# Four cross-attention transformer layers with expert and quantized feed-forwards over 2048 tokens

A Trainium2 kernel in Tile, and a series of changes to it. Each change is traced through the code, then its result is given.

The kernel keeps 2048 tokens in SBUF as four groups of 512 (`xs[g]`) and runs four layers of cross-attention plus feed-forward over them. In layer 0's feed-forward a `Dispatch` per half of the tokens scatters normalized rows to a DRAM buffer sorted by expert, `run_tiles` multiplies 24 tiles per half and stores `answers`, and `fetch` and `add` gather two answers per token and add them, weighted by a gate. `pipelined` interleaves the scatters, and part of the fetches and adds, with attention, so that the half holding groups 2 and 3 is fetched and added while layer 1's attention already works on earlier groups. TensorE fills PSUM tiles, ScalarE and VectorE empty them, and Pool issues the indirect DMAs. Tile's tracked dependencies and slot releases order the data, while `issue_after` adds edges without semaphores that only shape the order of issue.

## The inputs

The reference program's inputs, by name, type and shape:

~~~text
x: float32 [2, 1024, 256]
ctx_1024: float32 [2, 77, 256]
mask_Bx1xSxS2_bk1: bool [2, 1, 1024, 77]
mask_Bx1xSxS2_ik1: int32 [2, 1, 1024, 77]
mask_BxSxS2_ik1: int32 [2, 1024, 77]
mask_BxS2_bf1: bool [2, 77]
L0_xattn_Wq: float32 [256, 256]
L0_xattn_bq: float32 [256]
L0_xattn_Wk: float32 [256, 256]
L0_xattn_bk: float32 [256]
L0_xattn_Wv: float32 [256, 256]
L0_xattn_bv: float32 [256]
L0_xattn_Wo: float32 [256, 256]
L0_xattn_bo: float32 [256]
L0_ffn_gate_w: float32 [8, 256]
L0_ffn_gate_b: float32 [8]
L0_ffn_expert_w: float32 [8, 256, 256]
L0_ffn_expert_b: float32 [8, 256]
L1_xattn_wq: float32 [256, 256]
L1_xattn_wk: float32 [256, 256]
L1_xattn_wv: float32 [256, 256]
L1_xattn_wo: float32 [256, 256]
L1_xattn_bo: float32 [256]
L1_ffn_rhs: float32 [256, 256]
L2_xattn_gamma: float32 [256]
L2_xattn_beta: float32 [256]
L2_ffn_gate_weight: float32 [8, 256]
L2_ffn_e_score_correction_bias: float32 [8]
L2_ffn_gate_proj: float32 [8, 128, 256]
L2_ffn_up_proj: float32 [8, 128, 256]
L2_ffn_down_proj: float32 [8, 256, 128]
L3_xattn_Wq: float32 [256, 1024]
L3_xattn_Wk: float32 [256, 256]
L3_xattn_Wv: float32 [256, 256]
L3_xattn_Wo: float32 [1024, 256]
L3_xattn_rel_pos_bias: float32 [16, 768]
L3_ffn_router_w: float32 [256, 8]
L3_ffn_router_b: float32 [8]
L3_ffn_w1: float32 [8, 256, 1024]
L3_ffn_b1: float32 [8, 1024]
L3_ffn_w2: float32 [8, 1024, 256]
L3_ffn_b2: float32 [8, 256]
L3_ffn_ow1: float32 [256, 1024]
L3_ffn_ob1: float32 [1024]
L3_ffn_ow2: float32 [1024, 256]
L3_ffn_ob2: float32 [256]
~~~

## The kernel

This version passes the check below. Parts that the changes do not touch are left out, as marked.

~~~python
from contextlib import ExitStack
import concourse.bass as bass
import concourse.tile as tile
from concourse import bass_isa, mybir
from concourse._compat import with_exitstack
from concourse.ap import dram_disjoint_views
F32 = mybir.dt.float32
BF16 = mybir.dt.bfloat16
U8 = mybir.dt.uint8
I32 = mybir.dt.int32
U32 = mybir.dt.uint32
AF = mybir.ActivationFunctionType
ALU = mybir.AluOpType
AX = mybir.AxisListType
PSUM = bass.MemoryType.PSUM
DRAM = bass.MemoryType.DRAM
P = 128
D = 256
KC = D // P
NB, S = 2, 1024
NT = NB * S
G, J = 4, 4
GT = P * J
L = 77
H = 16
HD = 16
E = 8
CAP = 320
HID = 1024
INTER = 128
RELW = S + L - 1
MAXREL = 768
EPS = 1e-5
MASKED = -1e30
MAGIC = 12582912.0
ROW = 2 * D + 1
# ... lines 37 to 39 left out
HALF = 2
NTILE = 24
JH = 2 * J
NCH = -(-8 * L // P)
@with_exitstack
def tile_layers(ctx: ExitStack, tc: tile.TileContext, a: dict, out: bass.AP):
    nc = tc.nc
    cp = ctx.enter_context(tc.tile_pool(name="const", bufs=1))
    xp = ctx.enter_context(tc.tile_pool(name="xs", bufs=1))
    wp = ctx.enter_context(tc.tile_pool(name="w", bufs=6))
    work = ctx.enter_context(tc.tile_pool(name="work", bufs=2))
    st = ctx.enter_context(tc.tile_pool(name="st", bufs=3))
    ps1 = ctx.enter_context(tc.tile_pool(name="ps1", bufs=1, space=PSUM))
    pst = ctx.enter_context(tc.tile_pool(name="pst", bufs=2, space=PSUM))
    psr = ctx.enter_context(tc.tile_pool(name="psr", bufs=1, space=PSUM))
    dp = ctx.enter_context(tc.tile_pool(name="dram", bufs=1, space=DRAM))
    ps2 = ctx.enter_context(tc.tile_pool(name="ps2", bufs=2, space=PSUM))
    def pbig(name):
        return ps2.tile([P, 2, 512], F32, tag="p2", name=name)
    turn = [0]
    def pone(name):
        turn[0] += 1
        pool, tag = ((ps1, "p1"), (pst, "pt"))[turn[0] % 2]
        return pool.tile([P, 512], F32, tag=tag, name=name)
    def pmid(name):
        return ps1.tile([P, 512], F32, tag="p1", name=name)
    def pside(name):
        return psr.tile([P, 512], F32, tag="pr", name=name)
    def pturn(name):
        return pst.tile([P, 512], F32, tag="pt", name=name)
    cst = cp.tile([P, C_END], F32, name="cst")
    nc.sync.dma_start(cst, a["consts"])
    ident = cst[:, C_ID : C_ID + P]
    tokens = [xp.tile([P, J, ROW], F32, name=f"x{g}") for g in range(G)]
# ... lines 74 to 83 left out
    ctxT = cp.tile([P, KC, NB, L], F32, name="ctxT")
    nc.sync.dma_start(ctxT, a["ctxT"].rearrange("(c p) b k -> p c b k", p=P))
    neghalf = cp.tile([P, J], F32, name="neghalf")
    nc.gpsimd.memset(neghalf, -0.5)
    identb = cp.tile([P, P], BF16, name="identb")
    nc.vector.tensor_copy(identb, ident)
    ones = cp.tile([P, P], F32, name="ones")
    nc.gpsimd.memset(ones, 1.0)
    def rowvec(name, n=D, parts=P):
        t = cp.tile([parts, n], F32, name=f"r_{name}")
        nc.sync.dma_start(t, a[name].partition_broadcast(parts))
        return t
    def weight(shape, name):
        return wp.tile(shape, F32, tag="w", name=name)
    def load_square(dst, name):
        nc.sync.dma_start(dst, a[name].rearrange("(c p) n -> p c n", p=P))
    def ln_stats(x, name):
        stats = st.tile([P, J, 6], F32, tag="bns", name=f"bns_{name}")
        mv = st.tile([P, J, 2], F32, tag="mv", name=f"mv_{name}")
        rstd = st.tile([P, J], F32, tag="rstd", name=f"rstd_{name}")
        for j in range(J):
            nc.vector.bn_stats(stats[:, j, :], x[:, j, :])
            nc.vector.bn_aggr(mv[:, j, :], stats[:, j, :])
        nc.gpsimd.tensor_scalar(rstd, mv[:, :, 1], EPS, None, ALU.add)
        latest["rstd"] = nc.gpsimd.tensor_tensor(rstd, rstd, neghalf, ALU.pow).ins
        return mv, rstd
    def ln_apply(x, out_tile, stats, engine=nc.vector):
        mv, rstd = stats
        for j in range(J):
            engine.tensor_scalar(
                out_tile[:, j, :], x[:, j, :], mv[:, j, 0:1], rstd[:, j : j + 1],
                ALU.subtract, ALU.mult,
            )
    stats = {}
    latest = {}
    def measure(g, name):
        stats[g] = ln_stats(xs[g], name)
    def normalize(g, engine=nc.vector):
        ln_apply(xs[g], xns[g], stats.pop(g), engine)
    def turned(g, name):
        xnT = work.tile([P, KC, GT], F32, tag="xnT", name=f"xnT_{name}")
        for c in range(KC):
# ... lines 126 to 130 left out
            if c == 0:
                nc.scalar.copy(xnT[:, c, :], pt)
            else:
                nc.vector.tensor_copy(xnT[:, c, :], pt)
        return xnT
    def normed(g, name):
        measure(g, name)
        normalize(g)
        return turned(g, name)
# ... lines 140 to 148 left out
    def top_mask(v, n, k, name):
        lt = cst[:, C_LT8 : C_LT8 + 64] if n == 8 else cst[:, C_LT4 : C_LT4 + 16]
        lt = lt.rearrange("p (e i) -> p e i", i=n).unsqueeze(1).to_broadcast([P, J, n, n])
        other = v.unsqueeze(2).to_broadcast([P, J, n, n])
        this = v.unsqueeze(3).to_broadcast([P, J, n, n])
        gt = st.tile([P, J, n, n], F32, tag="tm_gt", name=f"gt_{name}")
        eq = st.tile([P, J, n, n], F32, tag="tm_eq", name=f"eq_{name}")
        rank = st.tile([P, J, n], F32, tag="tm_rank", name=f"rank_{name}")
# ... lines 157 to 162 left out
        m = st.tile([P, J, n], F32, tag="tm_m", name=f"m_{name}")
        nc.vector.tensor_scalar(m, rank, float(k), None, ALU.is_lt)
        return m
    def largest(v, n, name):
        hot = st.tile([P, J, n], F32, tag="hot", name=f"hot_{name}")
        mx = st.tile([P, J], F32, tag="lmx", name=f"lmx_{name}")
        left = cst[:, C_LEFT : C_LEFT + n].unsqueeze(1).to_broadcast([P, J, n])
        nc.vector.tensor_reduce(mx, v, AX.X, ALU.max)
        nc.vector.tensor_tensor(hot, v, bc(mx, n), ALU.is_equal)
        nc.vector.tensor_tensor(hot, hot, left, ALU.mult)
        nc.vector.tensor_reduce(mx, hot, AX.X, ALU.max)
        nc.vector.tensor_tensor(hot, hot, bc(mx, n), ALU.is_equal)
        return hot
    def bc(v, n):
        return v.unsqueeze(len(v.shape)).to_broadcast([*v.shape, n])
    def load_mask(t, name):
        nc.sync.dma_start(t, a[name].rearrange("(g p j) k -> p g (j k)", p=P, j=J))
        return t
    def mask_bias(mb, mask, op, value=MASKED):
        for g in range(G):
            nc.vector.tensor_scalar(mb[:, g], mask[:, g], 0.0, value, op, ALU.mult)
        return mb.rearrange("p g (j k) -> p g j k", k=L)
    def pipelined(n, *stages):
        for step in range(n + len(stages) - 1):
            for k, stage in enumerate(stages):
                if 0 <= step - k < n:
                    stage(step - k)
    def softmax16(s, scale, name):
        mx = st.tile([P, H], F32, tag="mx", name=f"mx_{name}")
        nc.vector.tensor_reduce(mx, s, AX.X, ALU.max)
        nc.gpsimd.tensor_tensor(s, s, bc(mx, L), ALU.subtract)
        nc.scalar.activation(s, s, AF.Exp, scale=scale)
        sm = st.tile([P, H], F32, tag="sm", name=f"sm_{name}")
        nc.vector.tensor_reduce(sm, s, AX.X, ALU.add)
        nc.vector.reciprocal(sm, sm)
        nc.gpsimd.tensor_tensor(s, s, bc(sm, L), ALU.mult)
    def transposed4(s, pool, name, n):
        pt = pone(f"pPT_{name}")[:L, :]
        for i in range(4):
            nc.tensor.transpose(pt[:, i * P : (i + 1) * P], s[:, i, :], ident)
        t = pool.tile([L, 4, P], F32, tag="PT", name=f"PT_{name}")
        tf = t.rearrange("k i q -> k (i q)")
        if n % 2 == 0:
            nc.scalar.copy(tf, pt)
        else:
            nc.vector.tensor_copy(tf, pt)
        return t
    rows = [dp.tile([NTILE * P, D], F32, name=f"rows{h}") for h in range(HALF)]
    class Dispatch:
        def __init__(self, lay, h):
# ... lines 213 to 215 left out
            self.answers = dp.tile([NTILE * P, D], F32, name=f"answers_{n}")
            self.views = iter(dram_disjoint_views(self.rows, 2 * JH))
            self.hot = cp.tile([P, 2, JH, E], F32, tag="d_hot", name=f"hot_{n}", bufs=2)
            self.gate = cp.tile([P, 2, JH], F32, tag="d_gate", name=f"gate_{n}", bufs=2)
            self.at = cp.tile([P, 2, JH], U32, tag="d_at", name=f"at_{n}", bufs=2)
            self.v = st.tile([P, JH, E], F32, tag="d_v", name=f"v_{n}", bufs=2)
            self.regs, self.ys = {}, {}
        def of_chosen(self, v, name):
            sel = st.tile([P, 2, JH, E], F32, tag="sel", name=f"sel_{name}", bufs=2)
            r = st.tile([P, 2, JH], F32, tag="selr", name=f"selr_{name}")
            nc.gpsimd.tensor_tensor(
                sel, self.hot, v.unsqueeze(1).to_broadcast([P, 2, JH, E]), ALU.mult
            )
            nc.vector.tensor_reduce(r, sel, AX.X, ALU.add)
            return r
        def plan(self, scale):
            n, hot, v = self.n, self.hot, self.v
            rest = st.tile([P, JH, E], F32, tag="rest", name=f"rest_{n}", bufs=1)
            left = cst[:, C_LEFT : C_LEFT + E].unsqueeze(1).to_broadcast([P, JH, E])
            for i, src in enumerate((v, rest)):
                mx = st.tile([P, JH], F32, tag="lmx2", name=f"lmx_{n}{i}")
                nc.vector.tensor_reduce(mx, src, AX.X, ALU.max)
                nc.vector.tensor_tensor(hot[:, i], src, bc(mx, E), ALU.is_equal)
                nc.vector.tensor_tensor(hot[:, i], hot[:, i], left, ALU.mult)
                nc.vector.tensor_reduce(mx, hot[:, i], AX.X, ALU.max)
                nc.vector.tensor_tensor(hot[:, i], hot[:, i], bc(mx, E), ALU.is_equal)
                if i == 0:
                    nc.vector.scalar_tensor_tensor(rest, hot[:, 0], -1e30, v, ALU.mult, ALU.add)
            both = st.tile([P, JH, E], F32, tag="both", name=f"both_{n}", bufs=1)
            nc.vector.tensor_tensor(both, hot[:, 0], hot[:, 1], ALU.add)
            tot = st.tile([P, E], F32, tag="totd", name=f"tot_{n}")
# ... lines 247 to 250 left out
            before = st.tile([P, JH, E], F32, tag="before", name=f"before_{n}", bufs=1)
# ... lines 252 to 257 left out
            nt = st.tile([P, E], F32, tag="nt", name=f"nt_{n}")
# ... lines 259 to 261 left out
            pre = st.tile([P, E, E], F32, tag="pre", name=f"pre_{n}", bufs=1)
            nc.vector.tensor_tensor(pre, lt, nt.unsqueeze(1).to_broadcast([P, E, E]), ALU.mult)
            first = st.tile([P, E], F32, tag="first", name=f"first_{n}")
            nc.vector.tensor_reduce(first, pre, AX.X, ALU.add)
            base = st.tile([P, E], F32, tag="base", name=f"base_{n}")
# ... lines 267 to 271 left out
            last = st.tile([P, E], F32, tag="last", name=f"last_{n}")
            nc.vector.tensor_tensor(last, first, nt, ALU.add)
            past = st.tile([1, NTILE, E], F32, tag="past", name=f"past_{n}", bufs=1)
# ... lines 275 to 279 left out
            ex = st.tile([1, NTILE], F32, tag="ex", name=f"ex_{n}")
            nc.vector.tensor_reduce(ex, past, AX.X, ALU.add)
            self.tab = cp.tile([1, NTILE], I32, tag="d_tab", name=f"tab_{n}", bufs=2)
# ... lines 283 to 286 left out
        def expert(self, t, engine):
            if (engine, t) not in self.regs:
                got = nc.values_load_multi_w_load_instructions(
                    self.tab[0:1, t : t + 8], engines=[engine], min_val=0, max_val=self.top,
                    skip_runtime_bounds_check_because="clamped when the table is made",
                )[1]
                self.regs.update({(engine, t + i): v for i, v in enumerate(got)})
            return self.regs[engine, t]
        def send(self, slots):
            for jh in slots:
                g, j = divmod(jh, J)
                for i in range(2):
                    nc.gpsimd.indirect_dma_start(
                        out=next(self.views),
                        out_offset=bass.IndirectOffsetOnAxis(
                            ap=self.at[:, i, jh : jh + 1], axis=0
                        ),
                        in_=xns[2 * self.h + g][:, j, :], in_offset=None,
                    )
        def fetch(self, g):
            self.ys[g] = ys = weight([P, 2 * J, D], f"ys_{self.n}{g}")
            for j in range(J):
                jh = J * (g % 2) + j
                for i in range(2):
                    nc.gpsimd.indirect_dma_start(
                        out=ys[:, 2 * j + i, :], out_offset=None, in_=self.answers,
                        in_offset=bass.IndirectOffsetOnAxis(
                            ap=self.at[:, i, jh : jh + 1], axis=0
                        ),
                    )
        def add(self, g):
            ys = self.ys.pop(g)
            for j in range(J):
                x, jh = xs[g][:, j, :], J * (g % 2) + j
                for i in range(2):
                    nc.vector.scalar_tensor_tensor(
                        x, ys[:, 2 * j + i, :], self.gate[:, i, jh : jh + 1], x,
                        ALU.mult, ALU.add,
                    )
    def run_tiles(ds, pool, answer, beside, *stages):
        pairs = [(d, t) for d in ds for t in range(0, NTILE, 2)]
        xes, made, ys = {}, {}, {}
        def part(pool, shape, tag, name, bufs):
            t = pool.tile(shape, F32, tag=tag, name=name, bufs=bufs)
            t = t.rearrange("p c q -> p (c q)" if len(shape) == 3 else "p c h k -> p (c h k)")
            return t[:, : 4 * D].rearrange("p (t d) -> p t d", d=D)
        def load(k):
            d, t = pairs[k]
            if k % 2 == 0:
                xes[k] = part(pool, [P, 2, 8, L], "s", f"xe_{d.n}{t}", 5)
                nc.sync.dma_start(
                    xes[k], d.rows[t * P : (t + 4) * P, :].rearrange("(t p) d -> p t d", p=P)
                )
        def turn(k):
            d, t = pairs[k]
            xe = xes[k - k % 2]
            px = pone(f"px_{d.n}{t}").rearrange("p (c t q) -> p c t q", c=KC, q=P)
            for i in range(2):
                for c in range(KC):
                    nc.tensor.transpose(
                        px[:, c, i, :], xe[:, t % 4 + i, c * P : (c + 1) * P], ident
                    )
            xT = pool.tile([P, KC, 2 * P], F32, tag="cT", name=f"xT_{d.n}{t}")
            xT = xT.rearrange("p c (t q) -> p c t q", q=P)
            nc.scalar.copy(xT, px)
            made[k] = xT
        def between(f):
            def stage(k):
                d, t = pairs[k]
                made[k] = f(f"{d.n}{t}", made[k], d, t)
            return stage
        def store(k):
            d, t = pairs[k]
            if k % 2 == 0:
                ys[k] = part(pool, [P, NCH, 2 * P], "PT", f"ye_{d.n}{t}", 2)
            y = ys[k - k % 2]
            answer(f"{d.n}{t}", y[:, t % 4 : t % 4 + 2], made.pop(k), d, t)
            if k % 2:
                nc.scalar.dma_start(
                    d.answers[(t - 2) * P : (t + 2) * P, :].rearrange("(t p) d -> p t d", p=P), y
                )
        def last(k):
            between(stages[-1])(k)
            store(k)
        pipelined(
            len(pairs), load, lambda k: None, turn, *map(between, stages[:-1]), last,
            lambda k: beside.get(k, lambda: None)(),
        )
    def wide(m):
        return min(P, 8 * L - m * P)
    def after(f):
        return lambda it: f(it // J) if it % J == J - 1 else None
    def attention_setup(ap, lay, wnames, bo, mask, bq=None, bk=None, bv=None):
        w4 = weight([P, 4, KC, D], f"w_{lay}")
        for i, n in enumerate(wnames):
            load_square(w4[:, i], n)
        wq, wk, wv, wo = (w4[:, i] for i in range(4))
        bo_r = rowvec(bo)
        if bq is not None:
            bcol = cp.tile([P, 2, KC], F32, name=f"bcol_{lay}")
            with nc.allow_non_contiguous_dma(reason="two bias vectors by partition"):
                for i, n in enumerate((bq, bk)):
                    nc.sync.dma_start(bcol[:, i, :], a[n].rearrange("(c p) -> p c", p=P))
# ... lines 390 to 392 left out
        for b in range(NB):
# ... lines 394 to 400 left out
            kT = ap.tile([P, KC, L], F32, tag="kT", name=f"kT_{lay}{b}")
# ... lines 402 to 408 left out
            kb = ap.tile([P, KC, E, L], F32, tag="kblk", name=f"kblk_{lay}{b}")
# ... lines 410 to 420 left out
            v = ap.tile([L, D], F32, tag="v", name=f"v_{lay}{b}")
            if bq is not None:
                nc.vector.tensor_tensor(v, pv, bv_r, ALU.add)
            else:
                nc.vector.tensor_copy(v, pv)
            vd = dp.tile([H * L, HD], F32, name=f"vd_{lay}{b}")
# ... lines 427 to 429 left out
            vr = ap.tile([P, 2, NCH, HD], F32, tag="vr", name=f"vr_{lay}{b}")
# ... lines 431 to 439 left out
            vb = ap.tile([P, 2, NCH, 8, HD], F32, tag="vblk", name=f"vblk_{lay}{b}")
            ind = cst[:, C_HEAD : C_HEAD + 8 * NCH].rearrange("p (m h) -> p m h", h=8)
            for i in range(2):
                nc.gpsimd.tensor_tensor(
                    vb[:, i], vr[:, i].unsqueeze(2).to_broadcast([P, NCH, 8, HD]),
                    bc(ind, HD), ALU.mult,
                )
            vblk.append(vb.rearrange("p i m h d -> p i m (h d)"))
        return lay, wq, wo, bo_r, bcol if bq is not None else None, mb, kblk, vblk
    def attention(ap, made, aside=None, arrive=None, then=()):
        lay, wq, wo, bo_r, bcol, mb, kblk, vblk = made
        qTs, ss = {}, {}
        def prepare(g):
            normalize(g)
            nc.gpsimd.tensor_tensor(
                xs[g], xs[g], bo_r.unsqueeze(1).to_broadcast([P, J, D]), ALU.add
            )
        def queries(g):
            xnT = turned(g, f"{lay}{g}")
            qT = ap.tile([P, KC, GT], F32, tag="qT", name=f"qT_{lay}{g}")
            for c in range(KC):
# ... lines 461 to 466 left out
                if bcol is not None:
                    nc.scalar.activation(
                        qT[:, c, :], pq, AF.Identity, bias=bcol[:, 0, c : c + 1]
                    )
                else:
                    nc.scalar.copy(qT[:, c, :], pq)
            qTs[g] = qT
        def scores(it):
            g, j = divmod(it, J)
            n = f"{lay}{g}{j}"
            s = ap.tile([P, 2, 8, L], F32, tag="s", name=f"s_{n}", bufs=5)
            for c in range(KC):
# ... lines 479 to 493 left out
                for i in range(2):
                    sv = sc[:, i].rearrange("p (h k) -> p h k", k=L)
                    mx = st.tile([P, 4], F32, tag="mxc", name=f"mx_{n}{c}{i}", bufs=6)
# ... lines 497 to 502 left out
                sm = st.tile([P, 8], F32, tag="smc", name=f"sm_{n}{c}", bufs=4)
                nc.vector.tensor_reduce(sm, s[:, c], AX.X, ALU.add)
                latest["sum"] = nc.vector.reciprocal(sm, sm).ins
                latest["scaled"] = nc.gpsimd.tensor_tensor(
                    s[:, c], s[:, c], bc(sm, L), ALU.mult
                ).ins
            ss[it] = s
        def values(it):
            if it % 2 == 0:
                return
            g, j0 = it // J, it % J - 1
            n = f"{lay}{g}{j0}"
            sp = [ss.pop(it - 1 + i).rearrange("p c h k -> p c (h k)") for i in range(2)]
            pc = pmid(f"pc_{n}").rearrange("p (c q) -> p c q", q=2 * P)
            for c in range(KC):
                t = ap.tile([P, NCH, 2 * P], F32, tag="PT", name=f"PT_{n}{c}")
                for m0 in range(0, NCH, 2):
                    ms = range(m0, min(m0 + 2, NCH))
                    pt = pturn(f"pPT_{n}{c}{m0}").rearrange("p (m q) -> p m q", q=2 * P)
                    for m in ms:
                        for k in range(2):
                            nc.tensor.transpose(
                                pt[: wide(m), m - m0, k * P : (k + 1) * P],
                                sp[k][:, c, m * P : m * P + wide(m)], ident,
                            )
                    w = wide(ms[-1])
                    if m0 == 0 or m0 == 4 and c == 0:
                        nc.scalar.copy(t[:w, m0 : ms[-1] + 1], pt[:w, : len(ms)])
                    else:
                        nc.vector.tensor_copy(t[:w, m0 : ms[-1] + 1], pt[:w, : len(ms)])
                for k in range(2):
                    for i in range(4):
                        m = i + k
                        cols = slice(32 * i, 32 * i + 32)
                        nc.tensor.matmul(
                            pc[cols, c, :], vblk[g // 2][: wide(m), c, m, cols],
                            t[: wide(m), m, :], start=(k == 0), stop=(k == 1),
                        )
            cT = ap.tile([P, KC, 2 * P], F32, tag="cT", name=f"cT_{n}")
            copied = nc.scalar.copy(cT, pc).ins
            if aside:
                aside(it // 2, copied)
            po = pmid(f"po_{n}").rearrange("p (j d) -> p j d", d=D)
            for k in range(2):
                for c in range(KC):
                    nc.tensor.matmul(
                        po[:, k, :], cT[:, c, k * P : (k + 1) * P], wo[:, c, :],
                        start=(c == 0), stop=(c == KC - 1),
                    )
            x = xs[g][:, j0 : j0 + 2, :]
            nc.vector.tensor_tensor(x, x, po, ALU.add)
        def last(it):
            values(it)
            if then and it % J == J - 1:
                then[0](it // J)
        begin = (lambda g: measure(g, f"{lay}{g}"), prepare, queries)
        for f in begin:
            f(0)
        def ahead(it):
            g, j = divmod(it, J)
            if g + 1 < G and j < 3:
                begin[j](g + 1)
            if arrive and j % 3 == 0 and g + 2 < G:
                arrive[j // 3](g + 2, latest["sum"])
        pipelined(
            G * J, ahead, scores, lambda it: None, lambda it: None, last, *map(after, then[1:])
        )
    def layer0_attention(ap, then):
# ... lines 571 to 585 left out
    def layer0_ffn():
        made = {}
        def loads():
            ew = []
            for c in range(KC):
                t = weight([P, E, D], f"ew{c}")
                nc.sync.dma_start(
                    t, a["L0_ffn_expert_w"][:, c * P : (c + 1) * P, :].rearrange("e p o -> p e o")
                )
                ew.append(t.rearrange("p e o -> p (e o)"))
            gw = cp.tile([P, KC, E], F32, name="gw0")
            nc.sync.dma_start(gw, a["gate0T"].rearrange("(c p) e -> p c e", p=P))
            gb = rowvec("L0_ffn_gate_b", E)
            eb = weight([P, E * D], "eb0")
            nc.sync.dma_start(
                eb, a["L0_ffn_expert_b"].rearrange("e o -> (e o)").partition_broadcast(P)
            )
            made.update(ew=ew, gw=gw, gb=gb, eb=eb)
            made["d"] = [Dispatch("f0", h) for h in range(HALF)]
        def measured(g):
            if g == 0:
                loads()
            measure(g, f"f0{g}")
        def logits(g):
            n, d = f"f0{g}", made["d"][g // 2]
            normalize(g)
            pl = small_logits(turned(g, n), made["gw"], n)
            nc.vector.tensor_tensor(
                d.v[:, J * (g % 2) : J * (g % 2) + J], pl,
                made["gb"].unsqueeze(1).to_broadcast([P, J, E]), ALU.add,
            )
            if g % 2:
                d.plan(D)
        def send(k):
            def stage(g):
                if g % 2:
                    with tc.issue_after(latest["scaled" if k < 2 else "rstd"]):
                        made["d"][g // 2].send((2 * k, 2 * k + 1))
            return stage
        def gates(g):
            if g % 2 == 0:
                return
            d = made["d"][g // 2]
            v = d.of_chosen(d.v, f"v_{d.n}")
            nc.vector.tensor_tensor(v[:, 1], v[:, 1], v[:, 0], ALU.subtract)
            ex = st.tile([P, JH], F32, tag="gex", name=f"gex_{d.n}")
            nc.scalar.activation(ex, v[:, 1], AF.Exp)
            one = st.tile([P, JH], F32, tag="gone", name=f"gone_{d.n}")
            nc.vector.tensor_scalar(one, ex, 1.0, None, ALU.add)
            nc.vector.reciprocal(d.gate[:, 0], one)
            nc.vector.tensor_tensor(d.gate[:, 1], ex, d.gate[:, 0], ALU.mult)
        def experts(fp):
            ew, eb = made["ew"], made["eb"]
            def compute(n, xT, d, t0):
                po = pbig(f"po_{n}")[:, 0].rearrange("p (t d) -> p t d", d=D)
                for i in range(2):
                    e = d.expert(t0 + i, mybir.EngineType.PE)
                    for c in range(KC):
                        nc.tensor.matmul(
                            po[:, i], xT[:, c, i, :], ew[c][:, bass.ds(e, D)],
                            start=(c == 0), stop=(c == KC - 1),
                        )
                return po
            def answer(n, y, po, d, t0):
                for i in range(2):
                    e = d.expert(t0 + i, mybir.EngineType.DVE)
                    latest["answer"] = nc.vector.tensor_tensor(
                        y[:, i], po[:, i], eb[:, bass.ds(e, D)], ALU.add
                    ).ins
            n = NTILE // 2
            run_tiles(
                made["d"], fp, answer,
                {
                    n + 2: lambda: (fetch(0), fetch(1)),
                    n + 9: lambda: add(0, latest["answer"]),
                    2 * n - 1: lambda: add(1, latest["answer"]),
# ... lines 662 to 664 left out
        def fetch(g, _=None):
            made["d"][g // 2].fetch(g)
        def add(g, ins):
            with tc.issue_after(ins):
                made["d"][g // 2].add(g)
        return (measured, logits, *map(send, range(4)), gates), experts, (fetch, add)
    def layer1_setup(ap):
        return attention_setup(
            ap, "a1", ["L1_xattn_wq", "L1_xattn_wk", "L1_xattn_wv", "L1_xattn_wo"],
            "L1_xattn_bo",
            lambda: mask_bias(mb1, mask1, ALU.is_equal, -MASKED),
        )
    def quantize(dst, src, rs, tmp, vector_scale):
        if vector_scale:
            nc.vector.tensor_tensor(tmp, src, rs, ALU.mult)
            nc.vector.tensor_scalar(tmp, tmp, 127.0, -127.0, ALU.min, ALU.max)
            nc.vector.tensor_scalar(tmp, tmp, MAGIC, None, ALU.add)
        else:
            nc.vector.tensor_scalar(tmp, src, rs, 127.0, ALU.mult, ALU.min)
            nc.vector.tensor_scalar(tmp, tmp, -127.0, MAGIC, ALU.max, ALU.add)
        nc.vector.tensor_scalar(dst, tmp, MAGIC, None, ALU.subtract)
    def layer1_ffn():
        with tc.tile_pool(name="q8", bufs=2) as qp:
            rw = weight([P, KC, D], "rhs")
            load_square(rw, "L1_ffn_rhs")
            am = qp.tile([P, KC, D], F32, name="rhs_am", bufs=1)
# ... lines 691 to 694 left out
            rsc = qp.tile([P, D], F32, name="rhs_scale", bufs=1)
            nc.vector.tensor_tensor(rsc, am[:, 0, :], am[:, 1, :], ALU.max)
            nc.vector.tensor_scalar(rsc, rsc, 1e-12, 1.0 / 127.0, ALU.max, ALU.mult)
            rrs = qp.tile([P, D], F32, name="rhs_rs", bufs=1)
            nc.vector.reciprocal(rrs, rsc)
            rq = qp.tile([P, KC, D], BF16, name="rhs_q", bufs=1)
            quantize(
                rq, rw, rrs.unsqueeze(1).to_broadcast([P, KC, D]), am, True
            )
            for g in range(G):
# ... lines 705 to 708 left out
                lsc = st.tile([P, J], F32, tag="lsc", name=f"lsc_{n}")
                lrs = st.tile([P, J], F32, tag="lrs", name=f"lrs_{n}")
                nc.vector.tensor_reduce(lsc, xn, AX.X, ALU.max, apply_absolute_value=True)
                nc.vector.tensor_scalar(lsc, lsc, 1e-12, 1.0 / 127.0, ALU.max, ALU.mult)
                nc.vector.reciprocal(lrs, lsc)
                lq = qp.tile([P, J, D], BF16, tag="lq", name=f"lq_{n}")
                for j in range(J):
                    quantize(lq[:, j, :], xn[:, j, :], lrs[:, j : j + 1], xn[:, j, :], False)
                lqT = qp.tile([P, KC, J, P], BF16, tag="lqT", name=f"lqT_{n}")
                for c in range(KC):
                    pt = pst.tile([P, J, P], BF16, tag="pt", name=f"plq_{n}{c}")
# ... lines 720 to 722 left out
                for j in range(J):
# ... lines 724 to 730 left out
                    y = qp.tile([P, D], F32, tag="y8", name=f"y8_{n}{j}")
# ... lines 732 to 735 left out
    def layer2_attention(ctxn):
        mb = mask_bias(mask2.bitcast(F32), load_mask(mask2, "mask2"), ALU.is_equal)
        gamma, beta = rowvec("L2_xattn_gamma"), rowvec("L2_xattn_beta")
        with tc.tile_pool(name="a2", bufs=2) as ap:
            ss, sums = {}, {}
            def scores(g):
# ... lines 742 to 753 left out
                s = ap.tile([P, J, L], F32, tag="s2", name=f"s_{n}")
                nc.vector.tensor_tensor(s, sc, mb[:, g], ALU.add)
                mx = st.tile([P, J], F32, tag="mx2", name=f"mx_{n}")
# ... lines 757 to 759 left out
                sm = st.tile([P, J], F32, tag="sm2", name=f"sm_{n}")
# ... lines 761 to 763 left out
            def values(g):
                n, b, sm = f"a2{g}", g // 2, sums.pop(g)
                pt = transposed4(ss.pop(g), ap, n, 0)
                o = ap.tile([P, J, D], F32, tag="o2", name=f"o_{n}")
                for j in range(J):
                    po = pone(f"po_{n}{j}")[:, :D]
                    nc.tensor.matmul(po, pt[:, j, :], ctxn[:, b, :], start=True, stop=True)
                    nc.scalar.activation(o[:, j, :], po, AF.Copy, scale=sm[:, j : j + 1])
                ln_apply(o, o, ln_stats(o, f"{n}o"))
                nc.gpsimd.tensor_tensor(
                    o, o, gamma.unsqueeze(1).to_broadcast([P, J, D]), ALU.mult
                )
                nc.gpsimd.tensor_tensor(xs[g], xs[g], o, ALU.add)
            pipelined(G, scores, values)
    def layer2_ffn():
# ... lines 779 to 785 left out
        gw = cp.tile([P, KC, E], F32, name="gw2")
        nc.sync.dma_start(gw, a["router2T"].rearrange("(c p) e -> p c e", p=P))
        gb = rowvec("L2_ffn_e_score_correction_bias", E)
        with tc.tile_pool(name="f2", bufs=2) as fp:
            for g in range(G):
# ... lines 791 to 793 left out
                sc = st.tile([P, J, E], F32, tag="sc", name=f"sc_{n}")
# ... lines 795 to 797 left out
                ch = st.tile([P, J, E], F32, tag="ch", name=f"ch_{n}")
# ... lines 799 to 802 left out
                gs = st.tile([P, J, 4], F32, tag="gs", name=f"gs_{n}")
# ... lines 804 to 807 left out
                cw = st.tile([P, J, E], F32, tag="cw", name=f"cw_{n}")
                nc.vector.tensor_tensor(cw, sc, keep, ALU.mult)
                tot = st.tile([P, J], F32, tag="tot", name=f"tot_{n}")
# ... lines 811 to 814 left out
                hT = fp.tile([P, E, GT], F32, tag="hT", name=f"hT_{n}")
                for e in range(E):
# ... lines 817 to 823 left out
                    sg = fp.tile([P, GT], F32, tag="sg", name=f"sg_{n}{e}")
# ... lines 825 to 843 left out
    KV = 4
    HD3 = 64
    def rope(dst_halves, ps, cos, sin, pool, parts, heads, name):
        t1 = dst_halves[0]
        t2 = pool.tile([parts, heads, HD3], F32, tag=f"r2_{heads}", name=f"r2_{name}", bufs=1)
# ... lines 849 to 861 left out
    def layer3_setup(ap):
# ... lines 863 to 873 left out
        csk = ap.tile([L, 2, HD3], F32, name="csk")
        nc.sync.dma_start(csk, a["ropek"].rearrange("i k d -> k i d"))
        m3 = ap.tile([P, NB, L], U8, name="m3")
        nc.sync.dma_start(m3, a["mask3"].partition_broadcast(P))
        mb3 = cp.tile([P, NB, L], F32, name="mb3")
# ... lines 879 to 881 left out
        for b in range(NB):
# ... lines 883 to 888 left out
            kd = ap.tile([L, KV, 2, HD3], F32, tag="kd", name=f"kd{b}")
# ... lines 890 to 899 left out
            kT = ap.tile([P, KV, L], F32, tag="kT3", name=f"kT3{b}")
            nc.scalar.copy(kT, pkT)
            kb = cp.tile([P, KV, 2, L], F32, name=f"kblk3{b}")
# ... lines 903 to 916 left out
            vT = ap.tile([P, 2, L], F32, tag="vT3", name=f"vT3{b}")
            nc.scalar.copy(vT, pv)
            vd = dp.tile([H * L, D], F32, name=f"vd3{b}")
            for g4 in range(KV):
                rows = slice(g4 % 2 * HD3, g4 % 2 * HD3 + HD3)
                for i2 in range(2):
                    vo = ap.tile([L, 2, D], F32, tag="vo3", name=f"vo3{b}{g4}{i2}")
# ... lines 924 to 939 left out
    def layer3_attention(route, wq, mb3, kblk, vds):
        with tc.tile_pool(name="a3", bufs=2) as ap, tc.tile_pool(name="a3c", bufs=1) as c3:
            cs = c3.tile([P, 2, 2, J, HD3], F32, name="cs")
# ... lines 943 to 949 left out
            for b, vd in enumerate(vds):
                vw = c3.tile([P, NC3, D], F32, name=f"vw3{b}")
# ... lines 952 to 959 left out
            def transpose(g):
                xnTs[g] = turned(g, f"a3{g}")
            begin = (lambda g: measure(g, f"a3{g}"), normalize, transpose)
            def ahead(it):
                g, j = divmod(it, J)
                if g + 1 < G and j < 3:
                    begin[j](g + 1)
            def queries(it):
                g, j = divmod(it, J)
                n, gb = f"a3{g}{j}", g % 2
                rb = ap.tile([P, H, L], F32, tag="rb", name=f"rb_{n}")
# ... lines 971 to 985 left out
                q = ap.tile([P, H, HD3], F32, tag="q3", name=f"q_{n}")
# ... lines 987 to 991 left out
            def queries_turned(it):
                n, q = f"a3t{it}", qTs.pop(it)
                qT = ap.tile([P, 8, P], F32, tag="qT3", name=f"qT_{n}")
# ... lines 995 to 1004 left out
            def scores(it):
                g, j = divmod(it, J)
                n, qT, rb = f"a3{g}{j}", qTs.pop(it), rbs.pop(it)
                s = ap.tile([P, 2, 8, L], F32, tag="s3", name=f"s_{n}", bufs=3)
                for half in range(2):
# ... lines 1010 to 1025 left out
                    mx = st.tile([P, 8], F32, tag="mx3", name=f"mx_{n}{half}", bufs=4)
# ... lines 1027 to 1031 left out
                    sm = st.tile([P, 8], F32, tag="smc", name=f"sm_{n}{half}", bufs=4)
# ... lines 1033 to 1036 left out
            def values(it):
                g, j = divmod(it, J)
                n, s = f"a3{g}{j}", ss.pop(it)
                t = ap.tile([P, NC3, P], F32, tag="PT3", name=f"PT_{n}")
                po = pmid(f"po_{n}")[:, :D]
                chunks = [(m, min(P, H * L - m * P)) for m in range(NC3)]
                for m0 in range(0, NC3, 4):
                    ms = chunks[m0 : m0 + 4]
                    pt = pturn(f"pPT_{n}{m0}").rearrange("p (m q) -> p m q", q=P)
                    for m, w in ms:
                        nc.tensor.transpose(pt[:w, m - m0, :], s[:, m * P : m * P + w], ident)
                    full = sum(w == P for _, w in ms)
                    nc.scalar.copy(t[:, m0 : m0 + full], pt[:, :full])
                    if full < len(ms):
                        w = ms[-1][1]
                        nc.vector.tensor_copy(t[:w, m0 + full], pt[:w, full])
                for m, w in chunks:
                    nc.tensor.matmul(
                        po, t[:w, m, :], vws[g // 2][:w, m, :], start=(m == 0), stop=(m == NC3 - 1)
                    )
                nc.vector.tensor_tensor(xs[g][:, j, :], xs[g][:, j, :], po, ALU.add)
# ... lines 1058 to 1060 left out
    NSLOT = E * CAP
    buf = dp.tile([NSLOT + NT, ROW], F32, name="buf")
    NONE = 1e6
    none = []
    def clear(ins, dst):
        if not none:
            t = mp.tile([P, ROW], F32, name="none")
# ... lines 1068 to 1071 left out
        with tc.issue_after(ins):
# ... lines 1073 to 1078 left out
            else:
# ... lines 1080 to 1083 left out
                )
    def clear_tiles(i, ins):
        if i < 3 * HALF:
            n = NTILE * P // 3
            clear(ins, rows[i // 3][i % 3 * n : (i % 3 + 1) * n, :])
    def clear_slots(i, ins):
        n = (NSLOT + NT) // 12
        for k in (2 * i, 2 * i + 1) if i < 4 else (4 + i,):
            clear(ins, buf[k * n : (k + 1) * n, :])
    def layer3_ffn():
        rw = cp.tile([P, KC, E], F32, name="rw3")
        nc.sync.dma_start(rw, a["L3_ffn_router_w"].rearrange("(c p) e -> p c e", p=P))
        rb = rowvec("L3_ffn_router_b", E)
        NH = HID // P
        b1c = cp.tile([P, E + 1, NH], F32, name="b1c")
# ... lines 1099 to 1103 left out
        carry = cp.tile([P, E], F32, name="carry")
        over = cp.tile([P, 1], F32, name="over")
# ... lines 1106 to 1114 left out
        def measured(g):
            measure(g, f"f3{g}")
        def logits(g):
# ... lines 1118 to 1120 left out
            made[g] = lg = st.tile([P, J, E], F32, tag="lg", name=f"lg_{n}")
# ... lines 1122 to 1127 left out
        def send(g):
            n, lg = f"f3{g}", made.pop(g)
            hot = largest(lg, E, n)
            tot = st.tile([P, E], F32, tag="tot3", name=f"tot_{n}")
            nc.vector.tensor_reduce(tot, hot.rearrange("p j e -> p e j"), AX.X, ALU.add)
            pr = pside(f"pr_{n}")[:, :E]
            nc.tensor.matmul(pr, tri, tot, start=True, stop=False)
            nc.tensor.matmul(pr, ones, carry, start=False, stop=True)
            nc.vector.tensor_tensor(carry, carry, tot, ALU.add)
            rank = st.tile([P, J, E], F32, tag="rank3", name=f"rank3_{n}")
            before(rank, hot)
            first = st.tile([P, J], F32, tag="first3", name=f"first_{n}")
            sel = st.tile([P, J, E], F32, tag="sel3", name=f"sel_{n}")
            nc.vector.tensor_tensor(
                sel, hot, e320.unsqueeze(1).to_broadcast([P, J, E]), ALU.mult
            )
            nc.vector.tensor_reduce(first, sel, AX.X, ALU.add)
            nc.vector.tensor_tensor(
                rank, rank, pr.unsqueeze(1).to_broadcast([P, J, E]), ALU.add
            )
            nc.vector.tensor_tensor(rank, rank, hot, ALU.mult)
            r = st.tile([P, J], F32, tag="r3", name=f"r_{n}")
            nc.vector.tensor_reduce(r, rank, AX.X, ALU.add)
            o = st.tile([P, J, 1], F32, tag="o3", name=f"o_{n}")
            nc.vector.tensor_scalar(o[:, :, 0], r, float(CAP), None, ALU.is_ge)
            ot = st.tile([P, 1], F32, tag="ot3", name=f"ot_{n}")
            nc.vector.tensor_reduce(ot, o[:, :, 0], AX.X, ALU.add)
            po = pside(f"pov_{n}")[:, :1]
            nc.tensor.matmul(po, tri, ot, start=True, stop=False)
            nc.tensor.matmul(po, ones, over, start=False, stop=True)
            nc.vector.tensor_tensor(over, over, ot, ALU.add)
            os = st.tile([P, J, 1], F32, tag="os3", name=f"os_{n}")
            before(os, o)
            nc.vector.tensor_tensor(r, r, first, ALU.add)
            nc.vector.tensor_tensor(os[:, :, 0], os[:, :, 0], r, ALU.subtract)
            nc.vector.scalar_tensor_tensor(
                os[:, :, 0], os[:, :, 0], po, o[:, :, 0], ALU.add, ALU.mult
            )
            nc.vector.scalar_tensor_tensor(
                r, o[:, :, 0], float(NSLOT), r, ALU.mult, ALU.add
            )
            to = st.tile([P, J], U32, tag="to3", name=f"to_{n}")
            nc.vector.tensor_tensor(to, os[:, :, 0], r, ALU.add)
            for j in range(J):
                nc.gpsimd.indirect_dma_start(
                    out=next(views),
                    out_offset=bass.IndirectOffsetOnAxis(ap=to[:, j : j + 1], axis=0),
                    in_=tokens[g][:, j, :], in_offset=None,
                )
        def experts():
            outs = iter(dram_disjoint_views(out, E * 3 + 16))
            def load(n, fp, row0, rows, b2):
                m = -(-rows // P)
                xe = fp.tile([P, 4, ROW], F32, tag="xe", name=f"xe_{n}")
# ... lines 1182 to 1187 left out
                bt = fp.tile([P, D], F32, tag="b2", name=f"b2_{n}")
                nc.sync.dma_start(bt, b2.partition_broadcast(P))
                parts = [(i, min(P, rows - i * P)) for i in range(m)]
                xT = fp.tile([P, KC, GT], F32, tag="xT3", name=f"xT_{n}")
# ... lines 1192 to 1202 left out
                to = fp.tile([P, 4], U32, tag="ids", name=f"ids_{n}")
# ... lines 1204 to 1211 left out
            def hidden(n, fp, xT, rows, w1, b1):
                hT = fp.tile([P, NH, GT], F32, tag="hT3", name=f"hT_{n}")
# ... lines 1214 to 1222 left out
            def answer(n, fp, hT, w2, xe, to, parts):
                ye = fp.tile([P, 4, D], F32, tag="ye", name=f"ye_{n}")
                for i, w in parts:
                    po = pone(f"poe_{n}{i}")[:w, :D]
                    for h in range(NH):
                        nc.tensor.matmul(
                            po, hT[:, h, i * P : i * P + w], w2[:, h, :],
                            start=(h == 0), stop=(h == NH - 1),
                        )
                    nc.vector.tensor_tensor(ye[:w, i, :], po, xe[:w, i, :D], ALU.add)
                    nc.gpsimd.indirect_dma_start(
                        out=next(outs),
                        out_offset=bass.IndirectOffsetOnAxis(ap=to[:w, i : i + 1], axis=0),
                        in_=ye[:w, i, :], in_offset=None, bounds_check=NT - 1, oob_is_err=False,
                    )
            with tc.tile_pool(name="f3", bufs=2) as fp:
# ... lines 1239 to 1244 left out
                cnt = cp.tile([1, 1], I32, name="cnt")
# ... lines 1246 to 1261 left out
                def second(k):
                    w, (xe, xT, to, parts, rows) = made[k]
                    hT = hidden(f"e{k}", fp, xT, rows, w[0], (k - 1) % (E + 1))
                    made[k] = w[1], hT, xe, to, parts
                def third(k):
                    w2, hT, xe, to, parts = made.pop(k)
                    answer(f"e{k}", fp, hT, w2, xe, to, parts)
# ... lines 1269 to 1280 left out
    with tc.tile_pool(name="masks", bufs=1) as mp:
        mask0 = mp.tile([P, G, J * L], a["mask0"].dtype, name="mask0")
        mask1, mask2 = (
            mp.tile([P, G, J * L], a[f"mask{i}"].dtype, tag="mask", name=f"mask{i}")
            for i in (1, 2)
        )
        mb0 = mp.tile([P, G, J * L], BF16, name="mb0")
        mb1 = mp.tile([P, G, J * L], BF16, name="mb1")
        ctxn = mp.tile([L, NB, D], F32, name="ctxn")
        nc.sync.dma_start(ctxn, a["ctxn"].rearrange("b k d -> k b d"))
        with tc.tile_pool(name="at", bufs=2) as ap:
# ... lines 1292 to 1296 left out
        with tc.tile_pool(name="a3s", bufs=2) as ap:
# ... lines 1298 to 1324 left out
def _rope(np):
    inv = 1.0 / np.float32(10000.0) ** (np.arange(0, 64, 2, dtype=np.float32) / np.float32(64))
    f = np.repeat(np.outer(np.arange(S, dtype=np.float32), inv.astype(np.float32)), 2, axis=-1)
    sign = np.where(np.arange(64) < 32, -1.0, 1.0).astype(np.float32)
    return np.stack([np.cos(f), np.sin(f) * sign]).astype(np.float32)
# ... lines 1330 to 1355 left out
def kernel(**inputs):
# ... lines 1357 to 1361 left out
    aps = {
        k[3:]: nc.dram_tensor(k, v.shape, mybir.dt.from_np(v.dtype), kind="ExternalInput").ap()
        for k, v in arrays.items()
    }
    out = nc.dram_tensor("out_x", (NT, D), F32, kind="ExternalOutput").ap()
# ... lines 1367 to 1371 left out
~~~

## The check

Each version is built for the chip and then run in the instruction-level simulator with its race detector on. The run must end, and the outputs must be finite and agree with the reference within bounds. A version can fail by a data race (a PSUM bank conflict among them), a semaphore race, a deadlock, NaN or inf, wrong values, a read of memory that it has not written, or a refusal by the build. The simulator fills memory that was never written with NaN and refuses most reads of bytes that still belong to an earlier tile. Tile gives a tile its slot at its first write; tiles of one tag take their slots in the order in which the code first writes them, while other ready work may be reordered; a deadlock over slots is found when the kernel is built.

## Change 1, to the kernel above

~~~diff
--- before.py
+++ after.py
@@ -1,4 +1,4 @@
-from contextlib import ExitStack
+from contextlib import ExitStack, nullcontext
 import concourse.bass as bass
 import concourse.tile as tile
 from concourse import bass_isa, mybir
@@ -560,10 +560,12 @@
             f(0)
         def ahead(it):
             g, j = divmod(it, J)
+            if arrive and j == 0 and 1 <= g < G - 1:
+                arrive[1](g + 1, latest["sum"])
             if g + 1 < G and j < 3:
                 begin[j](g + 1)
-            if arrive and j % 3 == 0 and g + 2 < G:
-                arrive[j // 3](g + 2, latest["sum"])
+            if arrive and j == 1 and g + 2 < G:
+                arrive[0](g + 2, latest["scaled"])
         pipelined(
             G * J, ahead, scores, lambda it: None, lambda it: None, last, *map(after, then[1:])
         )
@@ -656,14 +658,15 @@
             run_tiles(
                 made["d"], fp, answer,
                 {
-                    n + 2: lambda: (fetch(0), fetch(1)),
-                    n + 9: lambda: add(0, latest["answer"]),
-                    2 * n - 1: lambda: add(1, latest["answer"]),
+                    n: lambda: (fetch(0), fetch(1)),
+                    n + 5: lambda: add(0, latest["answer"]),
+                    n + 9: lambda: add(1, latest["answer"]),
                 },
                 compute,
             )
-        def fetch(g, _=None):
-            made["d"][g // 2].fetch(g)
+        def fetch(g, ins=None):
+            with tc.issue_after(ins) if ins else nullcontext():
+                made["d"][g // 2].fetch(g)
         def add(g, ins):
             with tc.issue_after(ins):
                 made["d"][g // 2].add(g)
~~~

The change moves the layer 1 `fetch` and `add` calls to other steps, issues those fetches behind `latest["scaled"]`, and shifts the `run_tiles` hooks earlier. Two things are to be checked: whether each `add` reaches `xs[g]` before `measure(g)` reads it and after `fetch` filled its `ys`, and whether the new order of Pool instructions and `w` tiles leaves no cycle of waits.

`pipelined` calls `stage(step - k)`, so within a step `ahead(it)` precedes `scores(it - 1)`. With G = 4, `fetch(2)` is traced at it = 1 and `fetch(3)` at it = 5. `add(2)` comes at it = 4 and `add(3)` at it = 8, each printed above the `begin[j](g + 1)` that is `measure(2)` or `measure(3)`. In `run_tiles`, hook k follows `last(k + 1)`: hook 12 comes after the store at k = 11 that completes the first half's `answers`, and hooks 17 and 21 add groups 0 and 1 from their own `self.ys[g]`. Tile tracks `answers`, `ys` and `xs`, so adds wait for gathers and measures for adds.

`latest["scaled"]` and `latest["sum"]` always name instructions already traced, so these edges point backwards. Tag `w` has six slots. At hook 12 `ew0`, `ew1`, `eb0` and even a resident layer 1 `w4` leave two, which both `ys` tiles take. At `fetch(2)` all of these but `w4` have their last reader traced, and `add(2)` precedes `fetch(3)`. No slot waits on work behind its gather.

Verdict: it passes the check.

Result: the version passed the check.

## Change 2, to the kernel above

~~~diff
--- before.py
+++ after.py
@@ -105,7 +105,7 @@
             nc.vector.bn_stats(stats[:, j, :], x[:, j, :])
             nc.vector.bn_aggr(mv[:, j, :], stats[:, j, :])
         nc.gpsimd.tensor_scalar(rstd, mv[:, :, 1], EPS, None, ALU.add)
-        latest["rstd"] = nc.gpsimd.tensor_tensor(rstd, rstd, neghalf, ALU.pow).ins
+        nc.gpsimd.tensor_tensor(rstd, rstd, neghalf, ALU.pow)
         return mv, rstd
     def ln_apply(x, out_tile, stats, engine=nc.vector):
         mv, rstd = stats
@@ -115,7 +115,6 @@
                 ALU.subtract, ALU.mult,
             )
     stats = {}
-    latest = {}
     def measure(g, name):
         stats[g] = ln_stats(xs[g], name)
     def normalize(g, engine=nc.vector):
@@ -219,7 +218,7 @@
             self.gate = cp.tile([P, 2, JH], F32, tag="d_gate", name=f"gate_{n}", bufs=2)
             self.at = cp.tile([P, 2, JH], U32, tag="d_at", name=f"at_{n}", bufs=2)
             self.v = st.tile([P, JH, E], F32, tag="d_v", name=f"v_{n}", bufs=2)
-            self.regs, self.ys = {}, {}
+            self.regs = {}
         def of_chosen(self, v, name):
             sel = st.tile([P, 2, JH, E], F32, tag="sel", name=f"sel_{name}", bufs=2)
             r = st.tile([P, 2, JH], F32, tag="selr", name=f"selr_{name}")
@@ -304,23 +303,22 @@
                         in_=xns[2 * self.h + g][:, j, :], in_offset=None,
                     )
         def fetch(self, g):
-            self.ys[g] = ys = weight([P, 2 * J, D], f"ys_{self.n}{g}")
+            self.ys = weight([P, 2 * J, D], f"ys_{self.n}{g}")
             for j in range(J):
                 jh = J * (g % 2) + j
                 for i in range(2):
                     nc.gpsimd.indirect_dma_start(
-                        out=ys[:, 2 * j + i, :], out_offset=None, in_=self.answers,
+                        out=self.ys[:, 2 * j + i, :], out_offset=None, in_=self.answers,
                         in_offset=bass.IndirectOffsetOnAxis(
                             ap=self.at[:, i, jh : jh + 1], axis=0
                         ),
                     )
         def add(self, g):
-            ys = self.ys.pop(g)
             for j in range(J):
                 x, jh = xs[g][:, j, :], J * (g % 2) + j
                 for i in range(2):
                     nc.vector.scalar_tensor_tensor(
-                        x, ys[:, 2 * j + i, :], self.gate[:, i, jh : jh + 1], x,
+                        x, self.ys[:, 2 * j + i, :], self.gate[:, i, jh : jh + 1], x,
                         ALU.mult, ALU.add,
                     )
     def run_tiles(ds, pool, answer, beside, *stages):
@@ -502,10 +500,8 @@
                         )
                 sm = st.tile([P, 8], F32, tag="smc", name=f"sm_{n}{c}", bufs=4)
                 nc.vector.tensor_reduce(sm, s[:, c], AX.X, ALU.add)
-                latest["sum"] = nc.vector.reciprocal(sm, sm).ins
-                latest["scaled"] = nc.gpsimd.tensor_tensor(
-                    s[:, c], s[:, c], bc(sm, L), ALU.mult
-                ).ins
+                nc.vector.reciprocal(sm, sm)
+                nc.gpsimd.tensor_tensor(s[:, c], s[:, c], bc(sm, L), ALU.mult)
             ss[it] = s
         def values(it):
             if it % 2 == 0:
@@ -562,8 +558,8 @@
             g, j = divmod(it, J)
             if g + 1 < G and j < 3:
                 begin[j](g + 1)
-            if arrive and j % 3 == 0 and g + 2 < G:
-                arrive[j // 3](g + 2, latest["sum"])
+            if arrive and j % 2 and g + 2 < G:
+                arrive[j // 2](g + 2)
         pipelined(
             G * J, ahead, scores, lambda it: None, lambda it: None, last, *map(after, then[1:])
         )
@@ -617,11 +613,7 @@
             if g % 2:
                 d.plan(D)
         def send(k):
-            def stage(g):
-                if g % 2:
-                    with tc.issue_after(latest["scaled" if k < 2 else "rstd"]):
-                        made["d"][g // 2].send((2 * k, 2 * k + 1))
-            return stage
+            return lambda g: made["d"][g // 2].send((2 * k, 2 * k + 1)) if g % 2 else None
         def gates(g):
             if g % 2 == 0:
                 return
@@ -649,24 +641,20 @@
             def answer(n, y, po, d, t0):
                 for i in range(2):
                     e = d.expert(t0 + i, mybir.EngineType.DVE)
-                    latest["answer"] = nc.vector.tensor_tensor(
-                        y[:, i], po[:, i], eb[:, bass.ds(e, D)], ALU.add
-                    ).ins
+                    nc.vector.tensor_tensor(y[:, i], po[:, i], eb[:, bass.ds(e, D)], ALU.add)
             n = NTILE // 2
             run_tiles(
                 made["d"], fp, answer,
                 {
-                    n + 2: lambda: (fetch(0), fetch(1)),
-                    n + 9: lambda: add(0, latest["answer"]),
-                    2 * n - 1: lambda: add(1, latest["answer"]),
+                    n + 3: lambda: fetch(0), n + 7: lambda: (add(0), fetch(1)),
+                    2 * n - 1: lambda: add(1),
                 },
                 compute,
             )
-        def fetch(g, _=None):
+        def fetch(g):
             made["d"][g // 2].fetch(g)
-        def add(g, ins):
-            with tc.issue_after(ins):
-                made["d"][g // 2].add(g)
+        def add(g):
+            made["d"][g // 2].add(g)
         return (measured, logits, *map(send, range(4)), gates), experts, (fetch, add)
     def layer1_setup(ap):
         return attention_setup(
~~~

The change drops `latest` and every `issue_after` built on it, keeps one `self.ys` per `Dispatch`, and respaces the `fetch` and `add` calls. Two things are to be checked: whether every `add` runs before the next `fetch` of the same `Dispatch` rebinds `self.ys`, and whether `send`, `fetch` and `add` stay correct and free of deadlock with only Tile's tracked dependencies to order them.

For the first `Dispatch`, hook `n + 3` runs `fetch(0)`, hook `n + 7` runs the tuple `(add(0), fetch(1))` from left to right, and hook `2 * n - 1` = 23, the last of 24 pairs, runs `add(1)`. For the second, `j % 2` with `arrive[j // 2]` gives `fetch(2)` at it = 1, `add(2)` at 3, `fetch(3)` at 5 and `add(3)` at 7. Fetch and add alternate on each object, so at each `add` `self.ys` names the tile fetched for that `g`.

`issue_after` adds only edges without semaphores, so no data order rested on them. Scatters read `xns` and `self.at`; gathers read `self.answers`, which for the first `Dispatch` is fully stored by k = 11, before hook 15; adds read `ys` and the gate and write `xs`. Tile tracks all of these, and `measure(2)` and `measure(3)` come at it = 4 and 8, after their adds. Four `send` stages of two slots and two choices still take 16 views from `2 * JH` = 16. Tag `w` holds at most `ew0`, `ew1`, `eb0`, layer 1's `w4` and one unread `ys`: five of six slots, so no gather waits on a later reader.

Verdict: it passes the check.

Result: the version passed the check.

## Change 3, to the kernel above

~~~diff
--- before.py
+++ after.py
@@ -219,7 +219,7 @@
             self.gate = cp.tile([P, 2, JH], F32, tag="d_gate", name=f"gate_{n}", bufs=2)
             self.at = cp.tile([P, 2, JH], U32, tag="d_at", name=f"at_{n}", bufs=2)
             self.v = st.tile([P, JH, E], F32, tag="d_v", name=f"v_{n}", bufs=2)
-            self.regs, self.ys = {}, {}
+            self.regs = {}
         def of_chosen(self, v, name):
             sel = st.tile([P, 2, JH, E], F32, tag="sel", name=f"sel_{name}", bufs=2)
             r = st.tile([P, 2, JH], F32, tag="selr", name=f"selr_{name}")
@@ -304,23 +304,22 @@
                         in_=xns[2 * self.h + g][:, j, :], in_offset=None,
                     )
         def fetch(self, g):
-            self.ys[g] = ys = weight([P, 2 * J, D], f"ys_{self.n}{g}")
+            self.ys = weight([P, 2 * J, D], f"ys_{self.n}{g}")
             for j in range(J):
                 jh = J * (g % 2) + j
                 for i in range(2):
                     nc.gpsimd.indirect_dma_start(
-                        out=ys[:, 2 * j + i, :], out_offset=None, in_=self.answers,
+                        out=self.ys[:, 2 * j + i, :], out_offset=None, in_=self.answers,
                         in_offset=bass.IndirectOffsetOnAxis(
                             ap=self.at[:, i, jh : jh + 1], axis=0
                         ),
                     )
         def add(self, g):
-            ys = self.ys.pop(g)
             for j in range(J):
                 x, jh = xs[g][:, j, :], J * (g % 2) + j
                 for i in range(2):
                     nc.vector.scalar_tensor_tensor(
-                        x, ys[:, 2 * j + i, :], self.gate[:, i, jh : jh + 1], x,
+                        x, self.ys[:, 2 * j + i, :], self.gate[:, i, jh : jh + 1], x,
                         ALU.mult, ALU.add,
                     )
     def run_tiles(ds, pool, answer, beside, *stages):
~~~

The change replaces the dict `self.ys`, keyed by `g`, with a single attribute that `fetch` sets and `add` reads, leaving the call schedule alone. Two things are to be checked: whether `self.ys` at `add(0, ...)` and `add(1, ...)` names the tile that `fetch` filled for that same `g`, and whether the `w` slots of both fetched tiles are released in an order that later `weight` tiles can follow.

Hook `n + 2` = 14 runs `(fetch(0), fetch(1))`, and `made["d"][g // 2]` is the same object for both. `fetch(0)` binds `self.ys` to a tile and fills it through `self.at` columns 0 to 3. `fetch(1)` then rebinds `self.ys` to a second tile, filled through columns 4 to 7. `add(0, latest["answer"])` comes at hook 21, seven hooks later, and reads `self.ys`: the tile of group 1. It multiplies those rows by the gates of columns 0 to 3 and adds them to `xs[0]`. The first 512 tokens of batch 0 thus receive expert answers computed for tokens 512 to 1023. `add(1)` at hook 23 reads the right tile, and groups 2 and 3 alternate fetch and add at it = 0, 3, 4 and 7.

The slots give no stop. The first `ys` tile has its eight gathers as only accessors and is released after them; the second is released after `add(1)`, traced before `fetch(2)`. Every byte that `add(0)` reads is written and waited for, so the run ends with a wrong `xs[0]`, which layer 1's `measure(0)` carries onward.

Verdict: it gives wrong values.

Result: the version gave wrong values.

~~~text
output 0 (2, 1024, 256): relative error 2.835e-01 (under 2e-2 is asked for); farthest at (0, 461, 138): -14.138862609863281 for -70.76097869873047
~~~
